# A change to a kernel

A Trainium2 kernel in raw Bass. Each change is traced through the code before it is run; then its result is given, and at the end why.

## The inputs

From the reference program:

~~~python
kernel_name = 'mk_dlrm_tower_d1_rec_r8_d0b268'
~~~

The reference program's inputs, by name, type and shape:

~~~text
dense_ctx: float32 [512, 16]
ids: int32 [512, 39]
tbl_0: float32 [125000, 16]
tbl_1: float32 [1250, 16]
tbl_2: float32 [1000, 16]
tbl_3: float32 [125000, 16]
tbl_4: float32 [1000, 16]
tbl_5: float32 [1250, 16]
tbl_6: float32 [1250, 16]
tbl_7: float32 [125000, 16]
tbl_8: float32 [1000, 16]
tbl_9: float32 [125000, 16]
tbl_10: float32 [1000, 16]
tbl_11: float32 [12500, 16]
tbl_12: float32 [1000, 16]
tbl_13: float32 [1000, 16]
tbl_14: float32 [12500, 16]
tbl_15: float32 [12500, 16]
tbl_16: float32 [125000, 16]
tbl_17: float32 [12500, 16]
tbl_18: float32 [12500, 16]
tbl_19: float32 [1000, 16]
tbl_20: float32 [125000, 16]
tbl_21: float32 [1000, 16]
tbl_22: float32 [125000, 16]
tbl_23: float32 [125000, 16]
tbl_24: float32 [1000, 16]
tbl_25: float32 [1000, 16]
tbl_26: float32 [1000, 16]
tbl_27: float32 [12500, 16]
tbl_28: float32 [125000, 16]
tbl_29: float32 [12500, 16]
tbl_30: float32 [1000, 16]
tbl_31: float32 [1000, 16]
tbl_32: float32 [12500, 16]
tbl_33: float32 [1250, 16]
tbl_34: float32 [125000, 16]
tbl_35: float32 [12500, 16]
tbl_36: float32 [125000, 16]
tbl_37: float32 [1250, 16]
tbl_38: float32 [1250, 16]
W_top1: float32 [272, 512]
b_top1: float32 [512]
W_top2: float32 [512, 256]
b_top2: float32 [256]
W_top3: float32 [256, 1]
L0_rec_W0: float32 [1521, 128]
L0_rec_W1: float32 [4992, 128]
~~~

## The kernel

This version passes the check below. Lines that stand in the diff are not repeated here, as marked.

~~~python
from contextlib import ExitStack
# ... lines 2 to 68 stand in the diff
        eye_bf = sb("eye_bf", [128, 128], BF16)
        same_sb = sb("same_sb", [128, CHUNK])
        pair_w = sb("pair_w", [ROWS, PASSES, MAPS])
        mirror_w = sb("mirror_w", [ROWS, PASSES, MAPS])
        pair_hi = sb("pair_hi", [ROWS, PASSES, MAPS], F32R)
        pair_lo = sb("pair_lo", [ROWS, PASSES, MAPS], F32R)
# ... lines 75 to 89 stand in the diff
        prod_lo = [sb(f"prod_lo{i}", [ROWS, UNIT], F32R) for i in range(BUFFERS)]
# ... lines 91 to 154 stand in the diff
            sp.dma_start(rot_f32[:, :], rotations).then_inc(consts_in, 16)
            sp.dma_start(eye_sb[:, :], eye).then_inc(consts_in, 16)
            sp.dma_start(same_sb[:, :], same_row).then_inc(consts_in, 16)
            full = (PASSES - 1) * ROWS
            for dst, src in ((pair_w, W0_pairs), (mirror_w, W0_mirror)):
                sp.dma_start(dst[:, 0:PASSES - 1, :],
                             src[0:full, :].rearrange("(t p) o -> p t o", p=ROWS)).then_inc(pairs_in, 16)
                sp.dma_start(dst[0:LAST_ROWS, PASSES - 1, :], src[full:full + LAST_ROWS, :]).then_inc(pairs_in, 16)
            sp.dma_start(w1_sb[:, :, :], W1.rearrange("(m n) o -> n m o", n=MAPS)).then_inc(w1_in, 16)
            sp.dma_start(wt1[:, :, :], W_top1[0:2 * MAPS, :].rearrange("(k p) h -> p k h", p=128)).then_inc(top_in, 16)
            sp.dma_start(wt1_dense[:, :], W_top1[2 * MAPS:2 * MAPS + DENSE, :]).then_inc(top_in, 16)
            sp.dma_start(wt2[:, :, :], W_top2.rearrange("(k p) h -> p k h", p=128)).then_inc(top_in, 16)
            sp.dma_start(wt3[:, :], W_top3).then_inc(top_in, 16)
# ... lines 168 to 403 stand in the diff
    from concourse.bass_utils import run_bass_kernel_spmd
    field = np.arange(ROWS) % FIELDS
    distance = np.arange(ROWS) // FIELDS
    shifts = [0 * distance] + [PER_PASS * k + distance for k in range(PASSES)]
    rotations = np.concatenate([(field[:, None] == (field + s)[None, :] % FIELDS) for s in shifts], axis=1)
    eye = np.eye(128, dtype=np.float32)
    same_row = (np.arange(128)[:, None] // DIM == np.arange(CHUNK)[None, :])
    W0 = np.asarray(inputs["L0_rec_W0"]).reshape(FIELDS, FIELDS, MAPS)
    m = np.tile(np.arange(FIELDS), SHIFTS)
    n = (m + np.repeat(np.arange(SHIFTS), FIELDS)) % FIELDS
    arrays = {
        "ids": np.asarray(inputs["ids"]),
        **{f"tbl_{f}": np.asarray(inputs[f"tbl_{f}"]) for f in range(FIELDS)},
        "W0_pairs": np.ascontiguousarray(W0[m, n]),
        "W0_mirror": np.ascontiguousarray(W0[n, m]),
        "W1": np.asarray(inputs["L0_rec_W1"]),
        "dense_t": np.ascontiguousarray(np.asarray(inputs["dense_ctx"]).T),
        "W_top1": np.asarray(inputs["W_top1"]),
        "W_top2": np.asarray(inputs["W_top2"]),
        **{name: np.ascontiguousarray(np.asarray(inputs[name]).reshape(-1, 128).T)
           for name in ("b_top1", "b_top2", "W_top3")},
        "rotations": rotations.astype(np.float32),
        "eye": eye,
        "same_row": same_row.astype(np.float32),
    }
    nc = bacc.Bacc("TRN2", target_bir_lowering=False, num_devices=1)
    ap = {name: nc.dram_tensor(name, a.shape, mybir.dt.from_np(a.dtype), kind="ExternalInput").ap()
          for name, a in arrays.items()}
    out = nc.dram_tensor("out", (BATCH, 1), F32, kind="ExternalOutput").ap()
    build(nc, ap["ids"], [ap[f"tbl_{f}"] for f in range(FIELDS)], ap["W0_pairs"], ap["W0_mirror"], ap["W1"],
          ap["dense_t"], ap["W_top1"], ap["b_top1"], ap["W_top2"], ap["b_top2"], ap["W_top3"],
          ap["rotations"], ap["eye"], ap["same_row"], out)
    result = run_bass_kernel_spmd(nc, [arrays], core_ids=[0])
    return result.results[0]["out"]
~~~

## The check

Each version is built for the chip and then run in the instruction-level simulator with its race detector on. The run must end, and the outputs must be finite and agree with the reference within bounds. A version can fail by a data race, a semaphore race, a deadlock, NaN or inf, wrong values, a read of memory that it has not written, or a refusal by the build. The simulator fills memory that was never written with NaN and refuses most reads of bytes that still belong to an earlier tile.

## Change 1, to the kernel above

~~~diff
--- before.py
+++ after.py
@@ -2,67 +2,94 @@
 import concourse.bass as bass
 from concourse import mybir
 F32 = mybir.dt.float32
+F32R = mybir.dt.float32r
 BF16 = mybir.dt.bfloat16
-F32R = mybir.dt.float32r
 I32 = mybir.dt.int32
 ALU = mybir.AluOpType
 ACT = mybir.ActivationFunctionType
 BATCH, FIELDS, DIM, MAPS = 512, 39, 16, 128
 DENSE, HID1, HID2 = 16, 512, 256
+H1, H2 = HID1 // 128, HID2 // 128
 TILE = 128
-TURNS, HALVES = 2, 2
-TURN_ROWS = HALVES * TILE
+TILES = BATCH // TILE
 SHIFTS = FIELDS // 2 + 1
 PER_PASS = 3
 ROWS = PER_PASS * FIELDS
 PASSES = -(-SHIFTS // PER_PASS)
 LAST_ROWS = (SHIFTS - PER_PASS * (PASSES - 1)) * FIELDS
 UNITS = 4
-UNIT = TILE // UNITS * DIM
-UNIT_D = DIM // UNITS
+UNIT_B = TILE // UNITS
+UNIT = UNIT_B * DIM
+PART_D = DIM // UNITS
 CHUNK = 128 // DIM
-CHUNKS = TILE // CHUNK
-UNIT_CHUNKS = CHUNKS // UNITS
+UNIT_CHUNKS = UNIT_B // CHUNK
 AUG = FIELDS + 1
 SPLIT = ()
 LAG = 4
 BUFFERS = LAG + 1
-def turn_steps():
-    steps = []
-    for p in range(HALVES):
-        steps.append(("parts", p, 0, 0))
-        passes = [(u, k) for u in range(UNITS) for k in range(PASSES)]
-        waiting = []
-        for i in range(len(passes) + LAG):
-            if i < len(passes):
-                steps.append(("rotate", p, *passes[i]))
-            if waiting:
-                steps += waiting.pop(0)
-            if i >= LAG:
-                u, k = passes[i - LAG]
-                steps.append(("contract", p, u, k))
-                if k == PASSES - 1:
-                    own = range(u * UNIT_CHUNKS, (u + 1) * UNIT_CHUNKS)
-                    waiting = [[]] + [[("turn", p, c, 0)] * (c in own) + [("gram", p, c - 1, 0)] * (c - 1 in own)
-                                      for c in [*own, own[-1] + 1]]
-        steps += sum(waiting, [])
-    return steps
-STEPS = turn_steps()
-LAYER2, OUTPUT = ("layer2", 0, 0, 0), ("y", 0, 0, 0)
-HIDDEN = [("hidden", 0, i, 0) for i in range(HID1 // 128 + HID2 // 128)]
-def numbered(*which):
-    return {s: n for n, s in enumerate(s for s in STEPS if any(w(*s) for w in which))}
+SPLIT_AT = (30, 24, 21)
+SUM_GROUP = 3
+SUM_FROM = 11
+def finish_steps(t):
+    return ([("sum", t, m, 0) for m in range(0, FIELDS, SUM_GROUP)]
+            + [("hidden", t, k, 0) for k in range(H1 + H2)] + [("y", t, 0, 0)])
+def schedule():
+    steps = [("split", 0, 0, 0)] + [("parts", 0, g, 0) for g in range(UNITS)]
+    later = []
+    passes = [(u, k) for u in range(UNITS) for k in range(PASSES)]
+    finish = []
+    todo = [(t, i) for t in range(TILES) for i in range(len(passes))]
+    for at in range(len(todo) + LAG):
+        if at < len(todo):
+            t, i = todo[at]
+            if t and i == 0:
+                while at and prepared < t:
+                    steps += [("split", t, 0, 0)] + [("parts", t, g, 0) for g in range(UNITS)]
+                    prepared = t
+            elif t + 1 < TILES and i == SPLIT_AT[t]:
+                steps.append(("split", t + 1, 0, 0))
+            elif t + 1 < TILES and i == SPLIT_AT[t] + 2:
+                steps += [("parts", t + 1, g, 0) for g in range(UNITS)]
+                prepared = t + 1
+            if at == 0:
+                prepared = 0
+            steps.append(("rotate", t, *passes[i]))
+            if t and i == SUM_FROM:
+                finish = finish_steps(t - 1)
+            if finish:
+                steps.append(finish.pop(0))
+        if later:
+            steps += later.pop(0)
+        if at >= LAG:
+            t, i = todo[at - LAG]
+            u, k = passes[i]
+            steps.append(("contract", t, u, k))
+            if k == PASSES - 1:
+                own = range(u * UNIT_CHUNKS, (u + 1) * UNIT_CHUNKS)
+                later = [[]] + [[("turn", t, c, 0)] * (c in own) + [("gram", t, c - 1, 0)] * (c - 1 in own)
+                                for c in [*own, own[-1] + 1]]
+    return steps + finish + sum(later, []) + finish_steps(TILES - 1)
+STEPS = schedule()
+class Fills:
+    def __init__(self, banks):
+        self.banks, self.number, self.of, self.before, self.last = banks, {}, {}, {}, {}
+    def add(self, step, bank):
+        self.before[step] = self.last.get(bank)
+        self.last[bank] = self.number[step] = len(self.number)
+        self.of[step] = self.banks[bank]
+    def up_to(self, step):
+        return self.number[step] + 1
 def build(nc, ids, tables, W0_pairs, W0_mirror, W1, dense_t, W_top1, b_top1, W_top2, b_top2, W_top3,
           rotations, eye, same_row, out):
     ctx = ExitStack()
     with ctx:
         def sb(name, shape, dt=F32):
             return ctx.enter_context(nc.sbuf_tensor(name, shape, dt))
-        def ring(name, n=2):
+        def banks(name, n):
             return [ctx.enter_context(nc.psum_tensor(f"{name}{i}", [128, 512], F32)) for i in range(n)]
         def sem(name):
             return ctx.enter_context(nc.semaphore(name))
-        ids_sb = sb("ids_sb", [TILE, TURNS * HALVES, FIELDS], I32)
+        ids_sb = sb("ids_sb", [TILE, TILES, FIELDS], I32)
         rot_f32 = sb("rot_f32", [ROWS, (1 + PASSES) * ROWS])
         rot = sb("rot", [ROWS, 1 + PASSES, ROWS], BF16)
         eye_sb = sb("eye_sb", [128, 128])
@@ -75,15 +102,15 @@
         w1_sb = sb("w1_sb", [MAPS, FIELDS, MAPS])
         wt1 = sb("wt1", [128, 2, HID1])
         wt1_dense = sb("wt1_dense", [DENSE, HID1])
-        wt2 = sb("wt2", [128, HID1 // 128, HID2])
-        wt3 = sb("wt3", [128, HID2 // 128])
-        bt1 = sb("bt1", [128, HID1 // 128])
-        bt2 = sb("bt2", [128, HID2 // 128])
+        wt2 = sb("wt2", [128, H1, HID2])
+        wt3 = sb("wt3", [128, H2])
+        bt1 = sb("bt1", [128, H1])
+        bt2 = sb("bt2", [128, H2])
         dense_sb = sb("dense_sb", [DENSE, BATCH])
-        emb = [sb(f"emb{p}", [TILE, FIELDS, DIM]) for p in range(HALVES)]
+        emb = [sb(f"emb{i}", [TILE, FIELDS, DIM]) for i in range(2)]
         rest = sb("rest", [TILE, FIELDS, DIM])
         parts = sb("parts", [TILE, DIM, ROWS], BF16)
-        parts_t = sb("parts_t", [ROWS, TILE, DIM], BF16)
+        parts_t = [sb(f"parts_t{i}", [ROWS, TILE, DIM], BF16) for i in range(2)]
         left = sb("left", [ROWS, TILE * DIM])
         prod = [sb(f"prod{i}", [ROWS, UNIT]) for i in range(BUFFERS)]
         prod_hi = [sb(f"prod_hi{i}", [ROWS, UNIT], F32R) for i in range(BUFFERS)]
@@ -91,64 +118,66 @@
         x1 = sb("x1", [MAPS, TILE * DIM])
         turned = [sb(f"turned{i}", [128, MAPS + FIELDS]) for i in range(2)]
         blocks = [sb(f"blocks{i}", [128, CHUNK, AUG]) for i in range(2)]
-        gram = sb("gram", [MAPS, AUG, TURN_ROWS])
-        z2 = sb("z2", [MAPS, TURN_ROWS])
-        h1 = sb("h1", [128, HID1 // 128, TURN_ROWS])
-        h2 = sb("h2", [128, HID2 // 128, TURN_ROWS])
+        gram = [sb(f"gram{i}", [MAPS, AUG, TILE]) for i in range(2)]
+        z2 = sb("z2", [MAPS, TILE])
+        h1 = sb("h1", [128, H1, TILE])
+        h2 = sb("h2", [128, H2, TILE])
         y_sb = sb("y_sb", [1, BATCH])
-        ring_b = ring("ring_b")
-        ring_t = ring("ring_t")
-        ring_x = ring("ring_x")
-        ring_g = ring("ring_g")
-        fill_b = numbered(lambda kind, *_: kind == "rotate")
-        fill_t = {}
-        for kind, p, i, k in STEPS:
-            if kind == "parts":
-                fill_t |= {("parts", p, u, 0): len(fill_t) + u for u in range(UNITS)}
-            if (kind == "rotate" and k == 0) or kind == "turn":
-                fill_t[kind, p, i, k] = len(fill_t)
-        fill_x = numbered(lambda kind, p, i, k: kind == "contract" and k == PASSES - 1)
-        fill_x |= {s: len(fill_x) + i for i, s in enumerate(HIDDEN)}
-        fill_g = numbered(lambda kind, *_: kind == "gram")
-        fill_g |= {LAYER2: len(fill_g), OUTPUT: len(fill_g) + 1}
-        block_no = numbered(lambda kind, *_: kind == "turn")
-        split_no = numbered(lambda kind, p, i, k: kind == "rotate" and k in SPLIT)
-        ids_in = sem("ids_in")
-        consts_in = sem("consts_in")
-        pairs_in = sem("pairs_in")
-        w1_in = sem("w1_in")
-        top_in = sem("top_in")
-        out_done = sem("out_done")
-        gathered = [sem(f"gathered{p}") for p in range(HALVES)]
-        emb_free = sem("emb_free")
-        split_step = sem("split_step")
+        factors = Fills(banks("factors", 2))
+        turns = Fills(banks("turns", 2))
+        sums = Fills(banks("sums", 2))
+        grams = Fills(banks("grams", 1))
+        tops = Fills(banks("tops", 1))
+        remainders, diagonals = {}, {}
+        unit_bank = 0
+        for s in STEPS:
+            kind, t, i, k = s
+            if kind == "rotate":
+                factors.add(s, len(factors.number) % 2)
+                if k in SPLIT:
+                    remainders[s] = len(remainders)
+            if kind == "turn":
+                diagonals[s] = len(diagonals)
+            if kind in ("parts", "turn") or (kind == "rotate" and k == 0):
+                turns.add(s, len(turns.number) % 2)
+            if kind == "contract" and k == 0:
+                unit_bank = 1 - unit_bank
+            if kind == "contract" and k == PASSES - 1:
+                sums.add(s, unit_bank)
+            if kind == "hidden":
+                over = t == TILES - 1
+                sums.add(s, i % 2 if over else 1 - unit_bank)
+            if kind == "gram":
+                grams.add(s, 0)
+            if (kind == "sum" and i == 0) or kind == "y":
+                tops.add(s, 0)
+        ids_in, consts_in, pairs_in = sem("ids_in"), sem("consts_in"), sem("pairs_in")
+        w1_in, top_in, out_written = sem("w1_in"), sem("top_in"), sem("out_written")
+        TOP_IN = 7 * 16
+        gathered = [sem(f"gathered{i}") for i in range(2)]
+        emb_read = sem("emb_read")
+        own_step = sem("own_step")
         parts_ready = sem("parts_ready")
         consts_ready = sem("consts_ready")
         pair_w_ready = sem("pair_w_ready")
+        factors_full, factors_out = sem("factors_full"), sem("factors_out")
+        turns_full, turns_out = sem("turns_full"), sem("turns_out")
+        sums_full, sums_out = sem("sums_full"), sem("sums_out")
+        grams_full, grams_out = sem("grams_full"), sem("grams_out")
+        tops_full, tops_out = sem("tops_full"), sem("tops_out")
         hi_ready = sem("hi_ready")
         lo_ready = sem("lo_ready")
         blocks_ready = sem("blocks_ready")
-        b_full, b_done = sem("b_full"), sem("b_done")
-        t_full, t_done = sem("t_full"), sem("t_done")
-        x_full, x_done = sem("x_full"), sem("x_done")
-        g_full, g_done = sem("g_full"), sem("g_done")
-        FREE = 2
         block = ctx.enter_context(nc.Block())
-        def is_free(fills, h, step):
-            return h * len(fills) + (fills[step] + 1)
-        def is_full(fills, h, step):
-            return h * len(fills) + (fills[step] + 1)
-        def is_out(fills, h, step):
-            return h * len(fills) + (fills[step] + 1 + FREE)
-        def bank(banks, fills, step):
-            return banks[fills[step] % 2]
         def unit(step):
             return slice(step[2] * UNIT, (step[2] + 1) * UNIT)
         def pass_rows(k):
             return slice(0, ROWS if k < PASSES - 1 else LAST_ROWS)
         def buffer(buffers, step):
-            return buffers[(step[2] * PASSES + step[3]) % BUFFERS]
-        assert all(len(f) % 2 == 0 for f in (fill_b, fill_t, fill_x, fill_g))
+            _, t, u, k = step
+            return buffers[((t * UNITS + u) * PASSES + k) % BUFFERS]
+        def batch_rows(t):
+            return slice(t * TILE, (t + 1) * TILE)
         @block.sync
         def _(sp):
             sp.dma_start(ids_sb[:, :, :], ids.rearrange("(t p) f -> p t f", p=TILE)).then_inc(ids_in, 16)
@@ -168,236 +197,221 @@
             sp.dma_start(bt1[:, :], b_top1).then_inc(top_in, 16)
             sp.dma_start(bt2[:, :], b_top2).then_inc(top_in, 16)
             sp.dma_start(dense_sb[:, :], dense_t).then_inc(top_in, 16)
-            sp.wait_ge(g_done, TURNS * len(fill_g) + FREE)
-            sp.dma_start(out.rearrange("b one -> one b"), y_sb[:, :]).then_inc(out_done, 16)
-            sp.wait_ge(out_done, 16)
+            sp.wait_ge(tops_out, len(tops.number))
+            sp.dma_start(out.rearrange("b one -> one b"), y_sb[:, :]).then_inc(out_written, 16)
+            sp.wait_ge(out_written, 16)
         @block.gpsimd
         def _(pool):
             pool.wait_ge(ids_in, 16)
-            for t in range(TURNS * HALVES):
-                if t >= HALVES:
-                    pool.wait_ge(emb_free, t - HALVES + 1)
+            for t in range(TILES):
+                if t >= 2:
+                    pool.wait_ge(emb_read, t - 1)
                 for f in range(FIELDS):
                     nc.gpsimd.indirect_dma_start(
-                        emb[t % HALVES][:, f, :], None, tables[f],
-                        bass.IndirectOffsetOnAxis(ap=ids_sb[:, t, f:f + 1], axis=0)).then_inc(gathered[t % HALVES], 16)
+                        emb[t % 2][:, f, :], None, tables[f],
+                        bass.IndirectOffsetOnAxis(ap=ids_sb[:, t, f:f + 1], axis=0)).then_inc(gathered[t % 2], 16)
         @block.vector
         def _(dve):
-            steps = 0
-            def step(ins):
-                nonlocal steps
-                steps += 1
-                ins.then_inc(split_step, 1)
-                dve.wait_ge(split_step, steps)
-            dve.sem_inc(b_done, FREE)
+            own = 0
+            def then_wait(ins):
+                nonlocal own
+                own += 1
+                ins.then_inc(own_step, 1)
+                dve.wait_ge(own_step, own)
             dve.wait_ge(consts_in, 48)
             nc.vector.tensor_copy(rot[:, :, :], rot_f32[:, :].rearrange("p (k q) -> p k q", q=ROWS)).then_inc(consts_ready, 1)
             nc.vector.tensor_copy(eye_bf[:, :], eye_sb[:, :]).then_inc(consts_ready, 1)
             for buf in blocks:
                 nc.vector.tensor_copy(buf[:, :, FIELDS:AUG].rearrange("p c one -> p (c one)"), same_sb[:, :]).then_inc(consts_ready, 1)
             dve.wait_ge(pairs_in, 64)
-            nc.vector.tensor_tensor(pair_w[:, 1:PASSES - 1, :], pair_w[:, 1:PASSES - 1, :],
-                                    mirror_w[:, 1:PASSES - 1, :], ALU.add).then_inc(pair_w_ready, 1)
-            nc.vector.tensor_tensor(pair_w[0:LAST_ROWS, PASSES - 1, :], pair_w[0:LAST_ROWS, PASSES - 1, :],
-                                    mirror_w[0:LAST_ROWS, PASSES - 1, :], ALU.add).then_inc(pair_w_ready, 1)
-            step(nc.vector.tensor_tensor(pair_w[:, 0, :], pair_w[:, 0, :], mirror_w[:, 0, :], ALU.add))
-            step(nc.vector.tensor_scalar(pair_w[0:FIELDS, 0, :], pair_w[0:FIELDS, 0, :], 0.5, None, ALU.mult))
-            for k in SPLIT:
+            for k in range(PASSES):
                 rows = pass_rows(k)
-                step(nc.vector.tensor_copy(pair_hi[rows, k, :], pair_w[rows, k, :]))
-                nc.vector.tensor_tensor(pair_lo[rows, k, :], pair_w[rows, k, :], pair_hi[rows, k, :].bitcast(F32),
-                                        ALU.subtract).then_inc(pair_w_ready, 1)
-            E_STEPS = 3
-            def split_embeddings(h, p):
-                dve.wait_ge(gathered[p], (h + 1) * (16 * FIELDS))
-                first = steps + p * E_STEPS
+                then_wait(nc.vector.tensor_tensor(pair_w[rows, k, :], pair_w[rows, k, :], mirror_w[rows, k, :], ALU.add))
+                if k == 0:
+                    then_wait(nc.vector.tensor_scalar(pair_w[0:FIELDS, 0, :], pair_w[0:FIELDS, 0, :], 0.5, None, ALU.mult))
+                if k in SPLIT:
+                    then_wait(nc.vector.tensor_copy(pair_hi[rows, k, :], pair_w[rows, k, :]))
+                    then_wait(nc.vector.tensor_tensor(pair_lo[rows, k, :], pair_w[rows, k, :],
+                                                      pair_hi[rows, k, :].bitcast(F32), ALU.subtract))
+            dve.sem_inc(pair_w_ready, 1)
+            def split_embeddings(t):
+                source = emb[t % 2][:, :, :]
                 high, mid, low = (parts[:, :, i * FIELDS:(i + 1) * FIELDS].rearrange("b d m -> b m d")
                                   for i in range(3))
-                nc.vector.tensor_copy(high, emb[p][:, :, :]).then_inc(split_step, 1)
-                dve.wait_ge(split_step, h * (E_STEPS * HALVES) + (first + 1))
-                nc.vector.tensor_tensor(rest[:, :, :], emb[p][:, :, :], high, ALU.subtract).then_inc(split_step, 1)
-                dve.wait_ge(split_step, h * (E_STEPS * HALVES) + (first + 2))
-                nc.vector.tensor_copy(mid, rest[:, :, :]).then_inc(split_step, 1)
-                dve.wait_ge(split_step, h * (E_STEPS * HALVES) + (first + 3))
-                dve.sem_inc(emb_free, 1)
+                dve.wait_ge(gathered[t % 2], (t // 2 + 1) * 16 * FIELDS)
+                then_wait(nc.vector.tensor_copy(high, source))
+                then_wait(nc.vector.tensor_tensor(rest[:, :, :], source, high, ALU.subtract))
+                dve.sem_inc(emb_read, 1)
+                then_wait(nc.vector.tensor_copy(mid, rest[:, :, :]))
                 nc.vector.tensor_tensor(low, rest[:, :, :], mid, ALU.subtract).then_inc(parts_ready, 1)
-            def multiply_pairs(h, step):
-                _, p, u, k = step
+            def multiply_pairs(s):
+                _, t, u, k = s
                 rows = pass_rows(k)
                 if k == 0:
-                    dve.wait_ge(t_done, is_out(fill_t, h, step))
-                dve.wait_ge(b_full, is_full(fill_b, h, step))
-                nc.vector.tensor_tensor(buffer(prod, step)[rows, :], left[rows, unit(step)],
-                                        bank(ring_b, fill_b, step)[rows, :], ALU.mult).then_inc(b_done, 1)
-            def take_remainder(h, step):
-                rows = pass_rows(step[3])
-                dve.wait_ge(hi_ready, is_full(split_no, h, step))
-                nc.vector.tensor_tensor(buffer(prod_lo, step)[rows, :], buffer(prod, step)[rows, :],
-                                        buffer(prod_hi, step)[rows, :].bitcast(F32), ALU.subtract).then_inc(lo_ready, 1)
-            with dve.Fori(0, TURNS) as h:
-                to_split = []
-                for s in STEPS:
-                    kind, p, i, k = s
-                    if kind == "parts":
-                        split_embeddings(h, p)
-                    if kind == "rotate":
-                        multiply_pairs(h, s)
-                        if k in SPLIT:
-                            to_split.append(s)
-                    if to_split and (to_split[0] != s or kind != "rotate"):
-                        take_remainder(h, to_split.pop(0))
-                    if kind == "turn":
-                        dve.wait_ge(t_done, is_out(fill_t, h, s))
-                        fields = turned[i % 2][:, MAPS:MAPS + FIELDS]
-                        nc.vector.tensor_tensor(blocks[i % 2][:, :, 0:FIELDS],
-                                                fields.unsqueeze(1).to_broadcast([128, CHUNK, FIELDS]),
-                                                same_sb[:, :].unsqueeze(2).to_broadcast([128, CHUNK, FIELDS]),
-                                                ALU.mult).then_inc(blocks_ready, 1)
+                    dve.wait_ge(turns_out, turns.up_to(s))
+                dve.wait_ge(factors_full, factors.up_to(s))
+                nc.vector.tensor_tensor(buffer(prod, s)[rows, :], left[rows, unit(s)],
+                                        factors.of[s][rows, :], ALU.mult).then_inc(factors_out, 1)
+            def take_remainder(s):
+                rows = pass_rows(s[3])
+                dve.wait_ge(hi_ready, remainders[s] + 1)
+                nc.vector.tensor_tensor(buffer(prod_lo, s)[rows, :], buffer(prod, s)[rows, :],
+                                        buffer(prod_hi, s)[rows, :].bitcast(F32), ALU.subtract).then_inc(lo_ready, 1)
+            def spread_fields(s):
+                c = s[2]
+                dve.wait_ge(turns_out, turns.up_to(s))
+                fields = turned[c % 2][:, MAPS:MAPS + FIELDS]
+                nc.vector.tensor_tensor(blocks[c % 2][:, :, 0:FIELDS],
+                                        fields.unsqueeze(1).to_broadcast([128, CHUNK, FIELDS]),
+                                        same_sb[:, :].unsqueeze(2).to_broadcast([128, CHUNK, FIELDS]),
+                                        ALU.mult).then_inc(blocks_ready, 1)
+            rotations_done = [s for s in STEPS if s[0] == "rotate"]
+            product = None
+            for s in STEPS:
+                kind, t, i, k = s
+                if kind == "split":
+                    split_embeddings(t)
+                if kind == "rotate":
+                    multiply_pairs(s)
+                    if product:
+                        take_remainder(product)
+                    product = s if k in SPLIT else None
+                    if product and s == rotations_done[-1]:
+                        take_remainder(product)
+                if kind == "turn":
+                    spread_fields(s)
         @block.scalar
         def _(act):
-            act.sem_inc(t_done, FREE)
-            act.sem_inc(x_done, FREE)
-            act.sem_inc(g_done, FREE)
-            with act.Fori(0, TURNS) as h:
-                for s in STEPS:
-                    kind, p, i, k = s
-                    if kind == "parts":
-                        for u in range(UNITS):
-                            part = (kind, p, u, 0)
-                            act.wait_ge(t_full, is_full(fill_t, h, part))
-                            nc.scalar.copy(parts_t[:, :, u * UNIT_D:(u + 1) * UNIT_D].rearrange("q b d -> q d b"),
-                                           bank(ring_t, fill_t, part)[0:ROWS, 0:UNIT_D * TILE // 2].bitcast(BF16).rearrange(
-                                               "q (d b) -> q d b", b=TILE)).then_inc(t_done, 1)
-                    if kind == "rotate" and k == 0:
-                        act.wait_ge(t_full, is_full(fill_t, h, s))
-                        nc.scalar.copy(left[:, unit(s)], bank(ring_t, fill_t, s)[0:ROWS, :]).then_inc(t_done, 1)
-                    if kind == "rotate" and k in SPLIT:
-                        act.wait_ge(b_done, is_out(fill_b, h, s))
-                        nc.scalar.copy(buffer(prod_hi, s)[pass_rows(k), :], buffer(prod, s)[pass_rows(k), :]).then_inc(hi_ready, 1)
-                    if kind == "contract" and k == PASSES - 1:
-                        act.wait_ge(x_full, is_full(fill_x, h, s))
-                        nc.scalar.copy(x1[:, unit(s)], bank(ring_x, fill_x, s)[:, :]).then_inc(x_done, 1)
-                    if kind == "turn":
-                        act.wait_ge(t_full, is_full(fill_t, h, s))
-                        nc.scalar.copy(turned[i % 2][:, :], bank(ring_t, fill_t, s)[:, 0:MAPS + FIELDS]).then_inc(t_done, 1)
-                    if kind == "gram":
-                        act.wait_ge(g_full, is_full(fill_g, h, s))
-                        at = p * TILE + i * CHUNK
-                        nc.scalar.copy(gram[:, :, at:at + CHUNK],
-                                       bank(ring_g, fill_g, s)[:, 0:CHUNK * AUG].rearrange(
-                                           "n (b m) -> n m b", m=AUG)).then_inc(g_done, 1)
-                act.wait_ge(g_full, is_full(fill_g, h, LAYER2))
-                nc.scalar.copy(z2[:, :], bank(ring_g, fill_g, LAYER2)[:, 0:TURN_ROWS]).then_inc(g_done, 1)
-                act.wait_ge(top_in, 7 * 16)
-                for n, s in enumerate(HIDDEN):
-                    one = n < HID1 // 128
-                    k = n if one else n - HID1 // 128
-                    act.wait_ge(x_full, is_full(fill_x, h, s))
-                    nc.scalar.activation((h1 if one else h2)[:, k, :], bank(ring_x, fill_x, s)[:, 0:TURN_ROWS],
-                                         ACT.Relu, bias=(bt1 if one else bt2)[:, k:k + 1]).then_inc(x_done, 1)
-                act.wait_ge(g_full, is_full(fill_g, h, OUTPUT))
-                nc.scalar.copy(y_sb[:, bass.ds(h * TURN_ROWS, TURN_ROWS)],
-                               bank(ring_g, fill_g, OUTPUT)[0:1, 0:TURN_ROWS]).then_inc(g_done, 1)
+            for s in STEPS:
+                kind, t, i, k = s
+                if kind == "parts":
+                    act.wait_ge(turns_full, turns.up_to(s))
+                    nc.scalar.copy(parts_t[t % 2][:, :, i * PART_D:(i + 1) * PART_D].rearrange("q b d -> q d b"),
+                                   turns.of[s][0:ROWS, 0:PART_D * TILE // 2].bitcast(BF16).rearrange(
+                                       "q (d b) -> q d b", b=TILE)).then_inc(turns_out, 1)
+                if kind == "rotate" and k == 0:
+                    act.wait_ge(turns_full, turns.up_to(s))
+                    nc.scalar.copy(left[:, unit(s)], turns.of[s][0:ROWS, :]).then_inc(turns_out, 1)
+                if kind == "rotate" and k in SPLIT:
+                    act.wait_ge(factors_out, factors.up_to(s))
+                    nc.scalar.copy(buffer(prod_hi, s)[pass_rows(k), :], buffer(prod, s)[pass_rows(k), :]).then_inc(hi_ready, 1)
+                if kind == "contract" and k == PASSES - 1:
+                    act.wait_ge(sums_full, sums.up_to(s))
+                    nc.scalar.copy(x1[:, unit(s)], sums.of[s][:, :]).then_inc(sums_out, 1)
+                if kind == "turn":
+                    act.wait_ge(turns_full, turns.up_to(s))
+                    nc.scalar.copy(turned[i % 2][:, :], turns.of[s][:, 0:MAPS + FIELDS]).then_inc(turns_out, 1)
+                if kind == "gram":
+                    act.wait_ge(grams_full, grams.up_to(s))
+                    nc.scalar.copy(gram[t % 2][:, :, i * CHUNK:(i + 1) * CHUNK],
+                                   grams.of[s][:, 0:CHUNK * AUG].rearrange("n (b m) -> n m b", m=AUG)).then_inc(grams_out, 1)
+                if kind == "sum" and i + SUM_GROUP >= FIELDS:
+                    first = (kind, t, 0, 0)
+                    act.wait_ge(tops_full, tops.up_to(first))
+                    nc.scalar.copy(z2[:, :], tops.of[first][:, 0:TILE]).then_inc(tops_out, 1)
+                if kind == "hidden":
+                    h, bias, n = (h1, bt1, i) if i < H1 else (h2, bt2, i - H1)
+                    act.wait_ge(top_in, TOP_IN)
+                    act.wait_ge(sums_full, sums.up_to(s))
+                    nc.scalar.activation(h[:, n, :], sums.of[s][:, 0:TILE], ACT.Relu, bias=bias[:, n:n + 1]).then_inc(sums_out, 1)
+                if kind == "y":
+                    act.wait_ge(tops_full, tops.up_to(s))
+                    nc.scalar.copy(y_sb[:, batch_rows(t)], tops.of[s][0:1, 0:TILE]).then_inc(tops_out, 1)
         @block.tensor
         def _(pe):
             mm = nc.tensor.matmul
-            def transpose_parts(h, p):
-                pe.wait_ge(parts_ready, h * HALVES + (p + 1))
-                for u in range(UNITS):
-                    part = ("parts", p, u, 0)
-                    pe.wait_ge(t_done, is_free(fill_t, h, part))
-                    dst = bank(ring_t, fill_t, part)[0:ROWS, 0:UNIT_D * TILE // 2].bitcast(BF16)
-                    for i in range(UNIT_D):
-                        last = nc.tensor.transpose(dst[:, i * TILE:(i + 1) * TILE], parts[:, u * UNIT_D + i, :], eye_bf[:, :])
-                    last.then_inc(t_full, 1)
-            def rotate(h, s):
-                _, p, u, k = s
-                moving = parts_t[:, u * TILE // UNITS:(u + 1) * TILE // UNITS, :].rearrange("q b d -> q (b d)")
+            def wait_free(fills, out_sem, s):
+                if fills.before[s] is not None:
+                    pe.wait_ge(out_sem, fills.before[s] + 1)
+            def transpose_parts(s):
+                _, t, g, _ = s
+                pe.wait_ge(parts_ready, t + 1)
+                wait_free(turns, turns_out, s)
+                dst = turns.of[s][0:ROWS, 0:PART_D * TILE // 2].bitcast(BF16)
+                for i in range(PART_D):
+                    last = nc.tensor.transpose(dst[:, i * TILE:(i + 1) * TILE], parts[:, g * PART_D + i, :], eye_bf[:, :])
+                last.then_inc(turns_full, 1)
+            def rotate(s):
+                _, t, u, k = s
+                moving = parts_t[t % 2][:, u * UNIT_B:(u + 1) * UNIT_B, :].rearrange("q b d -> q (b d)")
                 if k == 0:
-                    if u == 0:
-                        pe.wait_ge(t_done, is_out(fill_t, h, ("parts", p, UNITS - 1, 0)))
-                    pe.wait_ge(t_done, is_free(fill_t, h, s))
-                    mm(bank(ring_t, fill_t, s)[0:ROWS, :], rot[:, 0, :], moving, start=True, stop=True).then_inc(t_full, 1)
-                pe.wait_ge(b_done, is_free(fill_b, h, s))
-                mm(bank(ring_b, fill_b, s)[0:ROWS, :], rot[:, 1 + k, :], moving, start=True, stop=True).then_inc(b_full, 1)
-            def contract(h, s):
-                _, p, u, k = s
-                rows, source = pass_rows(k), ("rotate", p, u, k)
-                acc = bank(ring_x, fill_x, ("contract", p, u, PASSES - 1))[:, :]
+                    pe.wait_ge(turns_out, turns.up_to(("parts", t, UNITS - 1, 0)))
+                    wait_free(turns, turns_out, s)
+                    mm(turns.of[s][0:ROWS, :], rot[:, 0, :], moving, start=True, stop=True).then_inc(turns_full, 1)
+                wait_free(factors, factors_out, s)
+                mm(factors.of[s][0:ROWS, :], rot[:, 1 + k, :], moving, start=True, stop=True).then_inc(factors_full, 1)
+            def contract(s):
+                _, t, u, k = s
+                rows, source, fill = pass_rows(k), ("rotate", t, u, k), ("contract", t, u, PASSES - 1)
                 if k == 0:
-                    pe.wait_ge(x_done, is_free(fill_x, h, ("contract", p, u, PASSES - 1)))
+                    wait_free(sums, sums_out, fill)
                 if k in SPLIT:
-                    pe.wait_ge(lo_ready, is_full(split_no, h, source))
+                    pe.wait_ge(lo_ready, remainders[source] + 1)
                     hi, lo = buffer(prod_hi, source)[rows, :], buffer(prod_lo, source)[rows, :]
                     terms = [(pair_hi[rows, k, :], hi), (pair_lo[rows, k, :], hi), (pair_hi[rows, k, :], lo)]
                 else:
-                    pe.wait_ge(b_done, is_out(fill_b, h, source))
+                    pe.wait_ge(factors_out, factors.up_to(source))
                     terms = [(pair_w[rows, k, :], buffer(prod, source)[rows, :])]
                 for n, (weights, moving) in enumerate(terms):
-                    last = mm(acc, weights, moving, start=(k == 0 and n == 0),
+                    last = mm(sums.of[fill][:, :], weights, moving, start=(k == 0 and n == 0),
                               stop=(k == PASSES - 1 and n == len(terms) - 1))
                 if k == PASSES - 1:
-                    last.then_inc(x_full, 1)
-            def turn_over(h, s):
-                _, p, c, _ = s
+                    last.then_inc(sums_full, 1)
+            def turn_over(s):
+                _, t, c, _ = s
                 cols = slice(c * CHUNK * DIM, (c + 1) * CHUNK * DIM)
-                pe.wait_ge(t_done, is_free(fill_t, h, s))
-                both = bank(ring_t, fill_t, s)
-                nc.tensor.transpose(both[:, MAPS:MAPS + ROWS], left[:, cols], eye_sb[0:ROWS, 0:ROWS])
+                wait_free(turns, turns_out, s)
+                nc.tensor.transpose(turns.of[s][:, MAPS:MAPS + ROWS], left[:, cols], eye_sb[0:ROWS, 0:ROWS])
                 if c % UNIT_CHUNKS == 0:
-                    pe.wait_ge(x_done, is_out(fill_x, h, ("contract", p, c // UNIT_CHUNKS, PASSES - 1)))
-                nc.tensor.transpose(both[:, 0:MAPS], x1[:, cols], eye_sb[:, :]).then_inc(t_full, 1)
-            def gram_block(h, s):
-                _, p, c, _ = s
-                source = ("turn", p, c, 0)
-                pe.wait_ge(g_done, is_free(fill_g, h, s))
-                pe.wait_ge(blocks_ready, is_full(block_no, h, source))
-                mm(bank(ring_g, fill_g, s)[:, 0:CHUNK * AUG], turned[c % 2][:, 0:MAPS],
-                   blocks[c % 2][:, :, :].rearrange("p b m -> p (b m)"), start=True, stop=True).then_inc(g_full, 1)
+                    pe.wait_ge(sums_out, sums.up_to(("contract", t, c // UNIT_CHUNKS, PASSES - 1)))
+                nc.tensor.transpose(turns.of[s][:, 0:MAPS], x1[:, cols], eye_sb[:, :]).then_inc(turns_full, 1)
+            def gram_block(s):
+                _, t, c, _ = s
+                wait_free(grams, grams_out, s)
+                pe.wait_ge(blocks_ready, diagonals["turn", t, c, 0] + 1)
+                mm(grams.of[s][:, 0:CHUNK * AUG], turned[c % 2][:, 0:MAPS],
+                   blocks[c % 2][:, :, :].rearrange("p b m -> p (b m)"), start=True, stop=True).then_inc(grams_full, 1)
+            def layer2(s):
+                _, t, m0, _ = s
+                acc = tops.of["sum", t, 0, 0][:, 0:TILE]
+                if m0 == 0:
+                    wait_free(tops, tops_out, s)
+                    pe.wait_ge(w1_in, 16)
+                    pe.wait_ge(grams_out, grams.up_to(("gram", t, UNITS * UNIT_CHUNKS - 1, 0)))
+                for m in range(m0, min(m0 + SUM_GROUP, FIELDS)):
+                    last = mm(acc, w1_sb[:, m, :], gram[t % 2][:, m, :], start=(m == 0), stop=(m == FIELDS - 1))
+                if m == FIELDS - 1:
+                    last.then_inc(tops_full, 1)
+            def hidden(s):
+                _, t, i, _ = s
+                wait_free(sums, sums_out, s)
+                acc = sums.of[s][:, 0:TILE]
+                if i < H1:
+                    cols = slice(i * 128, (i + 1) * 128)
+                    pe.wait_ge(top_in, TOP_IN)
+                    mm(acc, wt1[:, 0, cols], gram[t % 2][:, FIELDS, :], start=True, stop=False)
+                    mm(acc, wt1_dense[:, cols], dense_sb[:, batch_rows(t)], start=False, stop=False)
+                    pe.wait_ge(tops_out, tops.up_to(("sum", t, 0, 0)))
+                    mm(acc, wt1[:, 1, cols], z2[:, :], start=False, stop=True).then_inc(sums_full, 1)
+                else:
+                    pe.wait_ge(sums_out, sums.up_to(("hidden", t, H1 - 1, 0)))
+                    for j in range(H1):
+                        last = mm(acc, wt2[:, j, (i - H1) * 128:(i - H1 + 1) * 128], h1[:, j, :], start=(j == 0), stop=(j == H1 - 1))
+                    last.then_inc(sums_full, 1)
+            def output(s):
+                t = s[1]
+                wait_free(tops, tops_out, s)
+                pe.wait_ge(sums_out, sums.up_to(("hidden", t, H1 + H2 - 1, 0)))
+                for j in range(H2):
+                    last = mm(tops.of[s][0:1, 0:TILE], wt3[:, j:j + 1], h2[:, j, :], start=(j == 0), stop=(j == H2 - 1))
+                last.then_inc(tops_full, 1)
             pe.wait_ge(consts_ready, 4)
-            pe.wait_ge(pair_w_ready, 2 + len(SPLIT))
-            with pe.Fori(0, TURNS) as h:
-                for s in STEPS:
-                    kind, p, *_ = s
-                    if kind == "parts":
-                        transpose_parts(h, p)
-                    if kind == "rotate":
-                        rotate(h, s)
-                    if kind == "contract":
-                        contract(h, s)
-                    if kind == "turn":
-                        turn_over(h, s)
-                    if kind == "gram":
-                        gram_block(h, s)
-                pe.wait_ge(w1_in, 16)
-                pe.wait_ge(g_done, is_out(fill_g, h, ("gram", HALVES - 1, CHUNKS - 1, 0)))
-                acc = bank(ring_g, fill_g, LAYER2)[:, 0:TURN_ROWS]
-                for m in range(FIELDS):
-                    last = mm(acc, w1_sb[:, m, :], gram[:, m, :], start=(m == 0), stop=(m == FIELDS - 1))
-                last.then_inc(g_full, 1)
-                pe.wait_ge(top_in, 7 * 16)
-                pe.wait_ge(g_done, is_out(fill_g, h, LAYER2))
-                for k in range(HID1 // 128):
-                    cols = slice(k * 128, (k + 1) * 128)
-                    pe.wait_ge(x_done, is_free(fill_x, h, HIDDEN[k]))
-                    acc = bank(ring_x, fill_x, HIDDEN[k])[:, 0:TURN_ROWS]
-                    mm(acc, wt1[:, 0, cols], gram[:, FIELDS, :], start=True, stop=False)
-                    mm(acc, wt1[:, 1, cols], z2[:, :], start=False, stop=False)
-                    mm(acc, wt1_dense[:, cols], dense_sb[:, bass.ds(h * TURN_ROWS, TURN_ROWS)], start=False,
-                       stop=True).then_inc(x_full, 1)
-                pe.wait_ge(x_done, is_out(fill_x, h, HIDDEN[HID1 // 128 - 1]))
-                for k in range(HID2 // 128):
-                    pe.wait_ge(x_done, is_free(fill_x, h, HIDDEN[HID1 // 128 + k]))
-                    acc = bank(ring_x, fill_x, HIDDEN[HID1 // 128 + k])[:, 0:TURN_ROWS]
-                    for j in range(HID1 // 128):
-                        last = mm(acc, wt2[:, j, k * 128:(k + 1) * 128], h1[:, j, :], start=(j == 0), stop=(j == HID1 // 128 - 1))
-                    last.then_inc(x_full, 1)
-                pe.wait_ge(x_done, is_out(fill_x, h, HIDDEN[-1]))
-                pe.wait_ge(g_done, is_free(fill_g, h, OUTPUT))
-                for j in range(HID2 // 128):
-                    last = mm(bank(ring_g, fill_g, OUTPUT)[0:1, 0:TURN_ROWS], wt3[:, j:j + 1], h2[:, j, :],
-                              start=(j == 0), stop=(j == HID2 // 128 - 1))
-                last.then_inc(g_full, 1)
+            pe.wait_ge(pair_w_ready, 1)
+            do = {"parts": transpose_parts, "rotate": rotate, "contract": contract, "turn": turn_over,
+                  "gram": gram_block, "sum": layer2, "hidden": hidden, "y": output}
+            for s in STEPS:
+                if s[0] in do:
+                    do[s[0]](s)
 def kernel(**inputs):
     import numpy as np
     import concourse.bacc as bacc
~~~

### Trace

1. Hunks in order.
 - Constants and scheduler: `TILES`=4, `H1`=4, `H2`=2, `schedule()` in place of the two-turn loop, and `Fills`, which holds per-step number, bank and predecessor.
 - Buffers: `parts_t` and `gram` become pairs, `gram`, `z2`, `h1` and `h2` shrink to 128 rows, `emb` stays a pair. PSUM becomes factors 2, turns 2, sums 2, grams 1, tops 1.
 - Semaphores: renamed, and the `FREE` priming is gone.
 - DVE, ACT, PE: `Fori` is removed and absolute counts are used; layer 2, hidden and output steps now interleave with the next tile.

2. Space. PSUM: 2+2+2+1+1 = 8 banks of 2 KiB, all of the 16 KiB per partition. SBUF: the largest terms are `gram` 2×20480, products 30720, `w1_sb` 19968, pair weights 14336, and `parts_t`, `left` and `x1` 8192 each. With the rest the sum is about 170,700 bytes, well under roughly 208 KiB. It fits.

3. Can the scheduler fail or lose steps? `SHIFTS`=20, `PASSES`=7, so 28 passes per tile. `SPLIT_AT[0]`=30 is never hit, so tile 1 falls to `while at and prepared < t`: split 1 and four parts are emitted before rotate(1,0,0). At at=0, `prepared = 0` is set before that read. Tile 2 is split at i=24 with parts at 26, tile 3 at 21 and 23. For t=3, `t + 1 < TILES` short-circuits before `SPLIT_AT[3]`. `later` holds six entries, popped on the six iterations after its assignment; the next assignment comes on the seventh. `finish` has 13+6+1=20 entries: 17 go at i=11..27 and three at the next tile's i=0..2. For tile 2 the remaining hidden 4, hidden 5 and y come from `steps + finish`. Nothing is lost.

4. Numbers. `self.last[bank] = self.number[step] = len(self.number)` evaluates the length first, so fills number 0,1,2,... in step order. Each full semaphore is raised by PE in step order. Each out semaphore has a single incrementing engine in the same order (DVE for factors, ACT for the others). No wait can be met by a foreign increment. First fills have `before` None, so the missing priming is replaced by `if fills.before[s] is not None`.

5. Sums is the unusual ring: a contract is numbered at k=6 but starts writing at k=0. Could a hidden fill enter its bank in between? `unit_bank` toggles at k=0, and a hidden takes `1 - unit_bank`. Take unit n in bank B. A hidden between (n,0) and (n,6) goes to A and waits for unit n-1's output. A hidden before (n,0) but after (n-1,6) goes to B, and (n,0) then has it as `before`. That hidden precedes (n,0) in PE order too, so no wait points forward. For tile 3, `i % 2` is used only once all contracts are finished. Accumulation groups open together stand in different banks, so a start flag clears no other group's bits; the Trainium skill (PSUM) gives the zero region as one whole bank across the quadrants written.

6. Tops: sum(t) opens at m0=0 after `wait_free`, and accumulates three fields per step through 39. `last.then_inc(tops_full, 1)` fires at m=38. y(t) waits for the z2 copy. y(t-1) comes at i=2 and sum(t) starts at i=11 of the next tile, so the groups do not overlap. The final count is 8, matching `len(tops.number)` on SP.

7. Is gram complete when layer 2 begins? The last contract of tile t-1 is at iteration 28t+3; gram 15 is popped at 28t+9 and sum starts at 28t+11. The wait is `grams.up_to(("gram", t, 15, 0))`, an earlier step. Overwrite: hidden 0..3 of t-1 read gram at i=24..27 of tile t, while the next writer of that half is gram of t+1. ACT waits for its `grams_full`, behind those reads on PE. The skill (TensorE) says matmuls start and complete in program order, so the read is finished.

8. `parts` is single: does DVE overwrite it while PE transposes? Split 1 follows the multiplies of tile 0 on DVE, each of which waited for `factors_full` from a rotate issued after the parts-0 transposes. Splits 2 and 3 likewise follow multiplies of tiles 1 and 2. `rest` has its previous reader closed by the same chain through `parts_ready`.

9. `parts_t[t % 2]`: parts of t+2 come on PE after every rotate of t, and ACT writes only after their `turns_full`. The reader waits at k=0 for `turns.up_to(("parts", t, 3, 0))`. Closed both ways.

10. Product buffers: five, global pass j. DVE writes j after rotate j is full; PE put contract j-5 in the preceding iteration, ahead of rotate j. `left` unit u of t+1 is rewritten at 28(t+1)+7u, while turns of (t,3) run at 28t+32..35 and unit 3 is rewritten at 28t+49. Units 0 to 2 have still more room, and contract waits cover the DVE readers of `left`. `x1` is rewritten later than `left`.

11. `turned` and `blocks`, parity c%2: PE does turn c after gram c-2, which waited for `blocks_ready` of c-2. So turn c's full proves both readers done. 16 chunks per tile keep the parity.

12. `z2`, `h1`, `h2`: each ACT write waits for a fill which PE completes after the preceding tile's readers. PE reads wait for `tops_out` of the sum, hidden H1-1 and hidden H1+H2-1 respectively. z2 now enters last in the hidden sum, with start on the first and stop on the last; the value is unaltered.

13. Gathers: tile 2 waits for `emb_read` ≥1, raised after both reads of `emb[0]` were waited on through `own_step`. `gathered` thresholds are 624, 624, 1248, 1248. Tile 2's increments begin only after the 624 wait passed. `sem_inc` is sequencer work and need not follow engine completion, but `then_wait` in front of both `sem_inc` uses closes that. `pair_w` likewise waits after every add and after the 0.5 scaling.

14. Deadlock: DVE, ACT and PE walk one STEPS order and each wait among them names the same or an earlier step. Within rotate k=0 the chain is PE, ACT, DVE, with PE needing only older fills. Split precedes parts. No cycle appears. `SPLIT` is empty, so the hi and lo paths are dead.

15. Operands: parts output is 512 bf16 in 256 fp32 columns; turns use 245 columns, gram 320, hidden 128. Start partitions are 0, and GpSimd touches no PSUM. Nothing illegal appears.

16. No fault was found. The riskiest access is hidden steps sharing the sums banks with contracts that are numbered later than they begin. `sums.add(s, i % 2 if over else 1 - unit_bank)` together with `wait_free(sums, sums_out, fill)` closes it. The forecast is a pass.

Verdict before the run: it passes the check (chance of passing: 90 in 100).

### Result

The version passed the check.

## Why change 1 passed

A near version deadlocked:

~~~text
DeadlockException: Deadlock detected!
simulate(): machine quiescent with 41 timeline(s) still parked — deadlock:
  core 0 I-1070: parked on SemWait { wait: SyncWait { sync_type: semaphore, id: 115, ant_name: Some("turns_full"), wait_mode: sem_ge_imm, wait_value: Some(30), wait_reg: None }, receive_overhead_ns: 8 }
  core 0 I-1714: parked on SemWait { wait: SyncWait { sync_type: semaphore, id: 120, ant_name: Some("grams_out"), wait_mode: sem_ge_imm, wait_value: Some(16), wait_reg: None }, receive_overhead_ns: 29 }
[cut]
~~~

From that version to this one (the hunks that bear on the fault; 4 others are left out):

~~~diff
--- before.py
+++ after.py
@@ -30,5 +30,5 @@
 SPLIT_AT = (30, 24, 21)
 SUM_GROUP = 3
-SUM_FROM = 8
+SUM_FROM = 11
 def finish_steps(t):
     return ([("sum", t, m, 0) for m in range(0, FIELDS, SUM_GROUP)]
@@ -143,4 +143,5 @@
             if kind == "contract" and k == 0:
                 unit_bank = 1 - unit_bank
+            if kind == "contract" and k == PASSES - 1:
                 sums.add(s, unit_bank)
             if kind == "hidden":
~~~

The deciding rule comes from the code: PE executes `STEPS` in order, so a step that waits on a later PE step's fill never gets past its wait. `layer2` at `m0 == 0` waits for `grams_out` up to gram 15 of its tile. That gram is popped at i=9 of the next tile; `SUM_FROM = 11` puts the sum behind it.

With `SUM_FROM = 8` the sum of tile 0 stands at i=8 of tile 1, ahead of turn 15 and gram 15. The message fits: `grams_out` ≥ 16 is gram 15 of tile 0. Before that sum, `turns` has 8 parts, 6 rotates at k=0 and 15 turns, 29 fills; the thirtieth, `turns_full` ≥ 30, is turn 15, which PE would issue after its blocked wait. Likely I-1714 is on PE and I-1070 on ACT; the message names no engine.

The near version also numbered sums at `k == 0`. Hidden 0 would then fall at i=21, between contracts (t,2,0) and (t,2,6). ACT would wait for a count that includes the unfinished contract, and hidden 1, in the same bank as hidden 0, would hold PE: a second cycle, not run. `if kind == "contract" and k == PASSES - 1:` makes the number follow the order of completion.

On a chip. No chip run of this version is shown, and a pass in the simulator leaves that open.

The trace in hindsight. The forecast was right. Step 7 decided it: gram 15 at 28t+9 precedes the sum at 28t+11, the very order the near version broke. Step 5 closed the other difference, late numbering with an early start. Step 10 is false twice. "turns of (t,3) run at 28t+32..35" should read 28t+33..36, since the first of the six `later` entries is empty. "Units 0 to 2 have still more room" is wrong: from the last turn of a unit to its rewrite is 13 iterations for every unit. The order it needed still holds. The pass settles the deadlock doubt of step 14 in the simulator. No step rested on left-out lines.

To carry over. When a delayed tail is interleaved into one static schedule, compute the iteration at which its last input is issued on the same engine and check that the tail starts later. When a fill spans many steps, check that its number follows the order of completion.
